# A change to a kernel

A Trainium2 kernel in raw Bass for eight cores. Each change is traced through the code before it is run; then its result is given, and at the end why.

## The inputs

From the reference program:

~~~python
kernel_name = 'mk_seq_postln_d1_jaxref_r4_085bc8'
~~~

The reference program's inputs, by name, type and shape, before any split over the cores:

~~~text
L0_attn_x: float32 [8, 1024, 256]
L0_attn_ln_gamma: float32 [256]
L0_attn_ln_beta: float32 [256]
L0_attn_Wq: float32 [256, 256]
L0_attn_bq: float32 [256]
L0_attn_Wk: float32 [256, 256]
L0_attn_bk: float32 [256]
L0_attn_Wv: float32 [256, 256]
L0_attn_bv: float32 [256]
L0_attn_Wo: float32 [256, 256]
L0_attn_bo: float32 [256]
L0_ffn_W_r: float32 [256, 256]
L0_ffn_W_k: float32 [256, 256]
L0_ffn_W_v: float32 [256, 256]
L0_ffn_mu_r: float32 [256]
L0_ffn_mu_k: float32 [256]
~~~

## The kernel

This version passes the check below. Parts that the changes do not touch are left out, as marked.

~~~python
from contextlib import ExitStack
import concourse.bass as bass
from concourse import mybir
F32 = mybir.dt.float32
F16 = mybir.dt.float16
I32 = mybir.dt.int32
ALU = mybir.AluOpType
ACT = mybir.ActivationFunctionType
AX = mybir.AxisListType
NCORES = 8
P = 128
L, D = 1024, 256
H, DH = 16, 16
HG = 4
NG = H // HG
NT = L // P
CH = 512
CT = CH // P
HALVES = L // CH
KC = D // P
PAIR = DH // 2
ROWS = PAIR * H
FEED = ((0, 2), (2, 4), (4, 6), (6, 7), (7, 8))
FEED_PLACE = ((0, 0), (1, 0), (0, 0), (1, 0), (1, 1))
BEFORE = {2: 0, 3: 1, 4: 1}
NE = len(FEED)
ET = max(t1 - t0 for t0, t1 in FEED)
ST = ET * P
# ... lines 29 to 31 left out
SLOTS = len(QPART)
STACK = SLOTS * DH
SHIFT = 2
HALF = P // 2
PAIRS = H // 2
GP = HG // 2
MROWS = SHIFT * HG
MSCALE = 2.0 ** -14
MASKED, SELECT = -65504.0, 32768.0
TINY = 1e-30
EXPONENT_MASK = 0x7F800000
VW = 32
RING = 4
VECTORS = ("gamma", "beta", "bq", "bk", "bv", "mu_r", "mu_k")
# ... lines 46 to 51 stand in the diff
WARM, WARM_LOADED, WARM_TURNED, WARM_STACKS = 20, 28, 7, 5
EARLY_BANKS = (S1_BANKS[2], ACC, DENSE, S2_BANKS[2], ACC, DENSE, S2_BANKS[2], DENSE)
START = 28.0
EARLY = 3
HUNGRY, STARVED, PATIENCE = 1.1, 0.27, 4.3
FIRST, LAST = ("split", "klow", "qlow", "mload"), ("x2",)
ORDER = {"S": ("12!", "T", "22!", "1!", "2!", "11!", "D!", "P", "12", "D"),
         "P": ("T", "12!", "11!", "P", "22!", "D!", "1!", "12", "D", "2!"),
         "D": ("22!", "D!", "T", "12!", "11!", "1!", "2!", "P", "D", "12")}
def packed(w):
    return [(0, 2), (1, 3)] if w <= CH // 2 else [(0,), (1,), (2,), (3,)]
def first_pass_items(t0, t1):
    out = []
# ... lines 65 to 69 left out
def second_pass_units(t0, t1):
    before, diagonal = list(range(t0)), list(range(t0, t1))
    order = before[:1]
    for j in range(max(t0, t1 - t0)):
        order += diagonal[j:j + 1] + before[1 + j:2 + j]
    return [(j, max(0, j - t0) * P, j >= t0) for j in order]
ITEMS = [first_pass_items(t0, t1) for t0, t1, g in STAGES]
UNITS = [(n, *u) for n, (t0, t1, g) in enumerate(STAGES) for u in second_pass_units(t0, t1)]
WIDTH = [(STAGES[n][1] - STAGES[n][0]) * P - o for n, j, o, _ in UNITS]
FIRST_UNIT = [min(U for U, u in enumerate(UNITS) if u[0] == n) for n in range(NS)]
LAST_UNIT = [max(U for U, u in enumerate(UNITS) if u[0] == n) for n in range(NS)]
DIAGONAL = [U for U, u in enumerate(UNITS) if u[3]]
ENTRIES = [(U, heads) for U in range(len(UNITS)) for heads in packed(WIDTH[U])]
# ... lines 83 to 110 stand in the diff
            (("xk", e), "DVE", 0.38 * tiles), (("kproj", e), "PE", us["PE"]), (("xr", e), "DVE", 0.38 * tiles),
            (("relu", e), "ACT", us["ACT"] + 0.1), (("square", e), "ACT", us["ACT"] + 0.1), (("rproj", e), "PE", us["PE"]),
            (("gate", e), "ACT", us["ACT"] + 0.1), (("kv", e), "PE", us["PE"]), (("ff", e), "DVE", us["DVE"] + 0.1),
            (("z", e), *(("POOL", us["POOL"]) if early else ("DVE", us["DVE"] + 0.1))),
            (("moments2", e), "DVE", 0.5 * tiles), (("rdev2", e), "POOL", 1.4),
            (("ln2", e), *(("ACT", 0.6 * tiles) if early else ("DVE", 0.4 * tiles))), (("out", e), "SP", 0.5)]
    def stage_maximum(n):
        return [(("highest", n), "DVE", 0.2)] * (STAGES[n][0] >= CT) + [
            (("split", n), "POOL", 0.9), (("mturn", n), "PE", 0.1), (("mrow", n), "ACT", 0.1 + 0.12 * (STAGES[n][1] - STAGES[n][0])),
            (("mload", n), "SP", 0.9)]
    landing = {"mload": 2.4, "write": 2.2, "stack": 2.8}
    chains = [[START + 30 + 8 * e, [(("x2", e), "POOL", 1.0 * (FEED[e][1] - FEED[e][0]))]] for e in range(NE)]
    chains += [[START + 4.0, [(("klow", 0), "POOL", 1.3), (("klow", 1), "POOL", 1.3), (("write", "k", 1, 1), "SP", 1.0)]],
# ... lines 124 to 130 left out
        kind = step[0]
# ... lines 132 to 148 left out
    mturn_use, dense_use = {}, {}
    now = START
    for _ in range(200000):
        if not (item < len(items) or piece < len(PIECES) or chains or feed < NE):
            break
        while True:
            able = [c for c in chains if c[1] and c[1][0][1] != "PE" and c[0] <= now and in_turn(c[1][0][0])
                    and (c[1][0][1] != "POOL" or free["POOL"] <= now + 0.1)]
            if not able:
                break
            chain = min(able, key=lambda c: (c[1][0][0][0] in LAST, c[1][0][0][0] not in FIRST, c[0]))
            step, engine, us = chain[1].pop(0)
            ahead.discard(step)
            start = max(free[engine], chain[0])
            free[engine] = start + us
            chain[0] = start + us + (landing.get(step[0], 2.2) if engine == "SP" else 0.15)
            steps.append(step)
            done(step, start, chain[0], chain)
# ... lines 167 to 182 stand in the diff
        first = (item < len(items) and s1_open
                 and all(stacks[u][STAGES[n][2]] <= now for u in range((STAGES[n][1] - 1) // CT + 1)))
        sums = (piece < len(PIECES) and cut.get(PIECES[piece][0], 1e9) <= now
                and (PIECES[piece] != (FIRST_UNIT[UNITS[PIECES[piece][0]][0]], 0) or acc_free <= now))
        U = ENTRIES[entries[entry]][0] if entry < len(ENTRIES) else 0
        second = (entry < len(ENTRIES) and s2_open and shifted[UNITS[U][0]] <= now
                  and (U < RING or LAST_PIECE[U - RING] < piece))
        backlog1, backlog2 = free["DVE"] - now, free["ACT"] - now
        whole1, whole2 = item % 2 == 0, entry % 2 == 0
        both1, both2 = first and whole1 and s1_two, second and whole2 and s2_two
        mixed = first and second
        if mixed and items[item][1] % 2 == entries[entry] % 2:
# ... lines 195 to 212 left out
        if kind_mode != mode:
            at = max(at, max(array) + 0.105)
        mode = kind_mode
        def stream(row, us):
            nonlocal at
            begin = max([at] + (array if row is None else [array[row]]))
            for r in (0, 1) if row is None else (row,):
                array[r] = begin + us
            at = begin + 0.004
            return begin + us
        if pick == "T":
            step = turns[0][1].pop(0)[0]
# ... lines 225 to 232 stand in the diff
                    _, i = items[item]
                    t, half, heads, w, diagonal = ITEMS[n][i]
# ... lines 235 to 241 stand in the diff
                else:
                    U, heads = ENTRIES[entries[entry]]
                    steps.append(("weights", entries[entry]))
                    end = stream(entries[entry] % 2, len(heads) * WIDTH[U] / 2400 + 0.022)
                    free["ACT"] = max(free["ACT"], end + 0.2) + len(heads) * WIDTH[U] / 1200 + 0.05
                    s2_read.append(free["ACT"] + 0.17)
                    entry += 1
                    if entry == len(entries) or ENTRIES[entries[entry]][0] != U:
                        cut[U] = 1e9 if U in DIAGONAL else free["ACT"] + 0.2
                        if U in DIAGONAL:
                            chains.append([free["ACT"] + 0.13, [(("cut", U), "POOL", 0.6)]])
            if len(pick) == 2:
                partner[steps[-2]] = steps[-1]
        elif pick == "P":
            U, k = PIECES[piece]
            steps.append(("pv", U, k))
            end = stream(None, WIDTH[U] / (2 if WIDTH[U] > CH // 2 else 1) * 4 / 2400 + 0.052) + 0.2
            piece += 1
            probs_read.append(end)
            if U == LAST_UNIT[UNITS[U][0]] and piece == LAST_PIECE[U] + 1:
                m = UNITS[U][0]
                chains.append([end, [(("osum", m), "ACT", 0.4), (("oturn", m), "PE", 0.11 * (STAGES[m][1] - STAGES[m][0])),
                                     (("onorm", m), "DVE", 0.5)]])
                acc_free = 1e9
        else:
            chain = fills[0]
            step, _, us = chain[1].pop(0)
# ... lines 269 to 276 stand in the diff
STEPS, PARTNER = attention_order()
# ... lines 278 to 284 stand in the diff
def banks_read(which):
    return {slot: 1 + max(use for s, use in which if s == slot) for slot, _ in which}.items()
def stage_read(n):
    return banks_read([S1_SLOT["max", n, i] for i in range(len(ITEMS[n]))])
def weights_made(U):
    return banks_read([S2_SLOT["weights", i] for i, (V, _) in enumerate(ENTRIES) if V == U])
SECOND_PASS = min(i for i, s in enumerate(STEPS) if s[0] in ("weights", "pv", *READ_BY))
def program(nc, x, vectors, wq, wk, wv, bo, wo, wr, wkk, wvv, cos, sin, out):
    ctx = ExitStack()
    with ctx:
        scope = [ctx]
        def sb(name, shape, dt=F32):
            return scope[-1].enter_context(nc.sbuf_tensor(name, shape, dt))
        def dram(name, shape, dt):
            return nc.dram_tensor(name, shape, dt, kind="Internal").ap()
        def sem(name):
            return ctx.enter_context(nc.semaphore(name))
        banks = [ctx.enter_context(nc.psum_tensor(f"bank{i}", [P, CH], F32)) for i in range(8)]
        q_dram = dram("q_parts", [HALVES, SLOTS, 2, ROWS, CH], F16)
        k_dram = dram("k_parts", [HALVES, SLOTS, 2, ROWS, CH], F16)
        ident = sb("ident", [P, P])
# ... lines 306 to 309 left out
        w_sb = {n: sb(f"w_{n}", [P, KC, D]) for n in weight}
# ... lines 311 to 315 left out
        x_sb = sb("x_sb", [P, NT, D])
# ... lines 317 to 333 left out
        mturn = sb("mturn", [MROWS, 2, CH], F16)
        osum = sb("osum", [P, 2, CH])
        orec = sb("orec", [P, NS, CT * HG])
        y1T = sb("y1T", [P, KC, L + 1])
        NORM0, NORM1, NORM2 = 0, HALVES, HALVES + NE
        stats = sb("stats", [P, HALVES + 2 * NE, CT, 6])
# ... lines 340 to 346 left out
        oattn = sb("oattn", [P, NT, D])
# ... lines 348 to 361 left out
        atT = sb("atT", [P, 2, KC, ST])
        y = sb("y", [P, 2, ET, D])
        y1 = sb("y1", [P, 2, ET, D])
# ... lines 365 to 371 left out
        s_x = [sem(f"x_loaded{i}") for i in range(HALVES + 1)]
        s_vectors, s_bo, s_ones = sem("vectors_loaded"), sem("bo_loaded"), sem("ones_rows_loaded")
        s_w = {n: sem(f"w_{n}_loaded") for n in weight}
        s_table = [sem(f"tables_loaded{u}") for u in range(HALVES)]
        s_written = [sem(f"parts_written{u}") for u in range(HALVES)]
        s_stack = [[sem(f"stack_loaded{u}{g}") for g in range(NG)] for u in range(HALVES)]
        s_mload = [sem(f"max_rows_loaded{n}") for n in range(NS)]
        s_out = [sem(f"out_written{e}") for e in range(NE)]
# ... lines 380 to 382 left out
        s_const, s_ident, s_mask, s_vones = sem("constant_steps"), sem("ident_set"), sem("mask_set"), sem("v_ones_set")
        s_onesrow, s_exponent, s_zero = sem("ones_set"), sem("exponent_set"), sem("zero_set")
        s_maskcopy = sem("mask_copied")
        s_squares, s_boundpart, s_boundsum = sem("weights_squared"), sem("bound_parts"), sem("bound_summed")
        s_bound, s_root, s_scalestep, s_scale = sem("bound_out"), sem("bound_roots"), sem("scale_steps"), sem("scales")
        s_bias, s_biasout, s_doubled, s_x2 = sem("bias_summed"), sem("bias_out"), sem("x_doubled"), sem("x2_made")
        s_stats, s_mv0, s_mv1, s_mv2 = sem("stats"), sem("mean_var0"), sem("mean_var1"), sem("mean_var2")
        s_vare, s_rdev0, s_rdev1, s_rdev2 = sem("var_eps"), sem("rdev0"), sem("rdev1"), sem("rdev2")
        s_xn, s_turned, s_xnT = sem("x_normalised"), sem("x_turned"), sem("xnT_out")
        s_proj = {n: sem(f"{n}_projected") for n in "qk"}
        s_mul = {n: sem(f"{n}_products") for n in "qk"}
        s_rot = {n: sem(f"{n}_rotated") for n in "qk"}
        s_high = {n: sem(f"{n}_high") for n in "qk"}
        s_latetable = sem("late_tables")
        s_halved = sem("vv_halved")
        s_values, s_valuesout = sem("early_values"), sem("early_values_out")
        s_shift, s_negative = sem("norm_shifts"), sem("max_negative")
        s_low = {n: sem(f"{n}_low") for n in "qk"}
        s1_filled = [sem(f"first_scores{s}") for s in range(N1)]
        s1_read = [sem(f"first_scores_read{s}") for s in range(N1)]
        s2_filled = [sem(f"second_scores{s}") for s in range(N2)]
        s2_read = [sem(f"weights_made{s}") for s in range(N2)]
        s_highest, s_mhighpart, s_split = sem("highest"), sem("max_high_part"), sem("max_split")
# ... lines 406 to 411 stand in the diff
            slot, use = S1_SLOT[step]
            return s1_filled[slot], use + 1
        def read(step):
            slot, use = S1_SLOT[step]
# ... lines 416 to 421 stand in the diff
            return bank_of(step)[:, 0:width(step[1]) * KC].rearrange("p (k t) -> p k t", k=KC)
        def projected(n, c):
            return banks[(S1_BANKS if n == "k" else S2_BANKS)[c]]
        def tokens(u):
            return slice(u * CH, (u + 1) * CH)
        def step_tokens(e, shift=0):
            return slice(FEED[e][0] * P + shift, FEED[e][1] * P + shift)
        def step_tiles(e):
            return slice(*FEED[e])
        def tiles_of(e):
            return FEED[e][1] - FEED[e][0]
        def width(e):
            return tiles_of(e) * P
        def tiled(buffer, e):
            b, t = FEED_PLACE[e]
            return buffer[:, b, t:t + tiles_of(e)]
        def turned(buffer, e):
            b, t = FEED_PLACE[e]
            return buffer[:, b, :, t * P:t * P + width(e)]
        with nc.Block() as block:
            @block.sync
            def _(sp):
                def load_weight(n):
                    sp.dma_start(w_sb[n][:, :, :], weight[n].rearrange("(k p) n -> p k n", p=P)).then_inc(s_w[n], 16)
                def load_x(i, t0, t1):
                    sp.dma_start(x_sb[:, t0:t1, :], x[t0 * P:t1 * P].rearrange("(t p) d -> p t d", p=P)).then_inc(s_x[i], 16)
# ... lines 448 to 450 left out
                def write_part(n, u, part):
                    made = (s_high, s_low)[part][n]
                    kept, which = (q_dram, QPART) if n == "q" else (k_dram, KPART)
                    held = [s for s in range(SLOTS) if which[s] == part]
# ... lines 455 to 492 left out
                for step in STEPS:
# ... lines 494 to 498 left out
                    elif kind == "mload":
                        n = step[1]
                        t0, t1, g = STAGES[n]
                        slot, use = S1_SLOT["mturn", n]
                        sp.wait_ge(s1_read[slot], use + 1)
# ... lines 504 to 515 left out
            def _(pool):
                constant = [0]
                def link(ins):
                    constant[0] += 1
                    ins.then_inc(s_const, 1)
                    pool.wait_ge(s_const, constant[0])
                variances = [0]
                def reciprocal_deviation(norm, i, tiles, moments, done):
                    n = norm + i
                    pool.wait_ge(moments, i + 1)
# ... lines 526 to 585 left out
                pool.memset(y1T[:, :, 0:1], 0.0).then_inc(s_zero, 1)
                pool.wait_ge(s_w["vv"], 16)
                pool.tensor_scalar(w_sb["vv"][:, :, :], w_sb["vv"][:, :, :], 0.5, 1.0, ALU.mult, ALU.mult).then_inc(s_halved, 1)
                for step in STEPS:
                    kind = step[0]
                    if kind == "cut":
                        U = step[1]
                        for slot, number in weights_made(U):
                            pool.wait_ge(s2_read[slot], number)
# ... lines 595 to 607 left out
                    elif kind == "split":
                        n = step[1]
                        t0, t1, g = STAGES[n]
# ... lines 611 to 613 left out
                        else:
                            for slot, number in stage_read(n):
                                pool.wait_ge(s1_read[slot], number)
# ... lines 617 to 628 left out
                    elif kind == "z" and step[1] < EARLY:
                        e = step[1]
                        pool.wait_ge(*read(("kv", e)))
                        pool.tensor_tensor(tiled(z, e), tiled(z, e), tiled(y1, e), ALU.add).then_inc(s_z[e], 1)
                    elif kind == "x2":
# ... lines 634 to 639 left out
                        pool.tensor_tensor(tokens_e, tokens_e, bias[:, :].unsqueeze(1).to_broadcast([P, tiles_of(e), D]),
                                           ALU.add).then_inc(s_x2, 1)
                    elif kind == "dx" and step[1] < EARLY:
                        e = step[1]
                        pool.wait_ge(*read(("yturn", e)))
                        pool.wait_ge(s_zero, 1)
                        if e in BEFORE:
                            pool.wait_ge(s_xr, BEFORE[e] + 1)
# ... lines 648 to 650 left out
            def _(dve):
                counted = [0]
                def moments(norm, i, src, tiles, done):
                    n = norm + i
                    for t in range(tiles):
                        ins = dve.bn_stats(stats[:, n, t, :], src[:, t, :])
                    counted[0] += 1
                    ins.then_inc(s_stats, 1)
                    dve.wait_ge(s_stats, counted[0])
                    for t in range(tiles):
                        ins = dve.bn_aggr(mv[:, n, t, :], stats[:, n, t, :])
                    ins.then_inc(done, 1)
                def normalise(norm, i, src, dst, tiles, moments_done, rdev_done, done):
                    n = norm + i
                    dve.wait_ge(moments_done, i + 1)
                    dve.wait_ge(rdev_done, i + 1)
                    for t in range(tiles):
                        ins = dve.tensor_scalar(dst[:, t, :], src[:, t, :], mv[:, n, t, 0:1], rdev[:, n, t:t + 1],
                                                ALU.subtract, ALU.mult)
                    ins.then_inc(done, 1)
                def products(n, u, c):
                    bank = projected(n, c)
                    b = col[:, BQ if n == "q" else BK, c:c + 1]
                    dve.wait_ge(s_proj[n], 2 * u + c + 1)
                    for table, dst in ((late_cos[n] if u else cos_sb[:, tokens(u)], mulc),
                                       (late_sin[n] if u else sin_sb[:, tokens(u)], muls)):
                        ins = dve.scalar_tensor_tensor(out=dst[:, c, :], in0=bank[:, :], scalar=b, in1=table[:, :],
                                                       op0=ALU.add, op1=ALU.mult)
                    ins.then_inc(s_mul[n], 1)
# ... lines 680 to 738 left out
                for step in STEPS:
                    kind = step[0]
                    if kind == "max":
                        n, i = step[1:]
                        t0, t1, g = STAGES[n]
                        t, half, heads, w, diagonal = ITEMS[n][i]
                        slot, use = S1_SLOT[step]
                        bank = banks[S1_BANKS[slot]]
# ... lines 747 to 749 left out
                        tiles, number = t1 - t0, len(heads)
                        at = (heads[0] % 2 * GP + heads[0] // 2) * tiles + t - t0
                        dve.tensor_reduce(mx[:, n % 2, half, at:at + tiles * (number - 1) + 1:tiles],
                                          bank[:, 0:number * w].rearrange("p (h w) -> p h w", h=number), AX.X, ALU.max)\
                           .then_inc(s1_read[slot], 1)
                    elif kind == "highest":
                        n = step[1]
                        t0, t1, g = STAGES[n]
                        m = HG * (t1 - t0)
                        for slot, number in stage_read(n):
                            dve.wait_ge(s1_read[slot], number)
# ... lines 761 to 764 left out
                    elif kind == "onorm":
                        n = step[1]
                        t0, t1, g = STAGES[n]
                        tiles = t1 - t0
                        dve.wait_ge(*filled(("oturn", n)))
                        by_query = bank_of(("oturn", n))[:, 0:tiles * P].rearrange("p (t h w) -> p t h w", h=HG, w=VW)
                        reciprocal = orec[:, n, 0:tiles * HG].rearrange("p (t h) -> p t h", h=HG)
                        dve.reciprocal(reciprocal, by_query[:, :, :, DH]).then_inc(s_orec, 1)
                        dve.wait_ge(s_orec, n + 1)
                        dve.tensor_tensor(oattn[:, t0:t1, g * HG * DH:(g + 1) * HG * DH]
                                          .rearrange("p t (h d) -> p t h d", h=HG), by_query[:, :, :, 0:DH],
                                          reciprocal.unsqueeze(3).to_broadcast([P, tiles, HG, DH]), ALU.mult)\
                           .then_inc(s1_read[S1_SLOT["oturn", n][0]], 1)
                    elif kind == "y":
                        e = step[1]
                        dve.wait_ge(*filled(("oproj", e)))
                        dve.wait_ge(s_x2, e + 1)
                        if e in BEFORE:
                            dve.wait_ge(s_y1[BEFORE[e]], 1)
                        dve.tensor_tensor(tiled(y, e), x_sb[:, step_tiles(e), :], rows(("oproj", e)), ALU.add)\
# ... lines 785 to 798 stand in the diff
                        dve.wait_ge(s_xr, BEFORE[e] + 1)
                        dve.tensor_tensor(turned(dx, e), y1T[:, :, step_tokens(e, 1)],
                                          y1T[:, :, step_tokens(e)], ALU.subtract).then_inc(s_dx[e], 1)
                    elif kind in ("xk", "xr"):
                        e = step[1]
                        dst, mu, used, made = (xk, MU_K, "kproj", s_xk) if kind == "xk" else (xr, MU_R, "rproj", s_xr)
                        dve.wait_ge(s_dx[e], 1)
                        if e in BEFORE:
                            dve.wait_ge(*filled((used, BEFORE[e])))
                        for k in range(KC):
                            ins = dve.scalar_tensor_tensor(out=turned(dst, e)[:, k, :], in0=turned(dx, e)[:, k, :],
                                                           scalar=col[:, mu, k:k + 1], in1=y1T[:, k, step_tokens(e)],
                                                           op0=ALU.mult, op1=ALU.add)
                        ins.then_inc(made, 1)
                    elif kind == "ff":
                        e = step[1]
                        dve.wait_ge(*filled(("kv", e)))
                        dve.wait_ge(*read(("rproj", e)))
                        if e in BEFORE:
                            dve.wait_ge(s_zo[BEFORE[e]], 1)
                        dve.scalar_tensor_tensor(out=tiled(z, e), in0=tiled(r_sb, e), scalar=1.0,
                                                 in1=rows(("kv", e)), op0=ALU.add, op1=ALU.mult)\
                           .then_inc(s1_read[S1_SLOT["kv", e][0]], 1)
                    elif kind == "z" and step[1] >= EARLY:
                        e = step[1]
                        dve.wait_ge(*read(("kv", e)))
                        dve.tensor_tensor(tiled(z, e), tiled(z, e), tiled(y1, e), ALU.add).then_inc(s_z[e], 1)
# ... lines 826 to 829 left out
                    elif kind == "ln2" and step[1] >= EARLY:
                        e = step[1]
                        if e in BEFORE:
                            dve.wait_ge(s_out[BEFORE[e]], 16)
                        normalise(NORM2, e, tiled(z, e), tiled(zo, e), tiles_of(e), s_mv2, s_rdev2, s_zo[e])
            @block.scalar
            def _(act):
# ... lines 837 to 841 left out
                def normalise(norm, i, src, dst, tiles, shifts, done):
                    n = norm + i
                    act.wait_ge(s_shift, shifts)
                    for t in range(tiles):
                        ins = act.activation(dst[:, t, :], src[:, t, :], ACT.Identity, bias=shift[:, n, t:t + 1],
                                             scale=rdev[:, n, t:t + 1])
                    ins.then_inc(done, 1)
# ... lines 849 to 853 left out
                def high(n, u):
                    sigma = 1.0 if u else scale[:, 0:1] if n == "q" else scale[:, 1:2]
                    act.wait_ge(s_scale, 1)
                    for c in range(2):
                        act.wait_ge(s_rot[n], 2 * u + c + 1)
                        act.activation(parts[n][:, u, 0, c], rot[n][:, c, :], ACT.Identity, scale=sigma).then_inc(s_high[n], 1)
                def values_out(t):
                    act.wait_ge(s_values, t + 1)
                    act.activation(v_pad[:, t, :, 0:DH], banks[EARLY_BANKS[t]][:, 0:D].rearrange("p (h d) -> p h d", h=H),
                                   ACT.Identity).then_inc(s_valuesout, 1)
# ... lines 864 to 880 left out
                act.activation(bias[:, :], banks[S2_BANKS[2]][:, 0:D], ACT.Identity).then_inc(s_biasout, 1)
# ... lines 882 to 891 left out
                for step in STEPS:
                    kind = step[0]
                    if kind == "weights":
# ... lines 895 to 901 left out
                        act.activation(probs[:, U % RING, heads[0]:heads[-1] + 1:2, 0:w],
                                       banks[S2_BANKS[slot]][:, 0:w * len(heads)]
                                       .rearrange("p (h t) -> p h t", h=len(heads)), ACT.Exp).then_inc(s2_read[slot], 1)
                    elif kind == "ln1" and step[1] < EARLY:
                        e = step[1]
                        act.wait_ge(s_rdev1, e + 1)
                        if e in BEFORE:
                            act.wait_ge(s_z[BEFORE[e]], 1)
                            act.wait_ge(*filled(("yturn", BEFORE[e])))
                        normalise(NORM1, e, tiled(y, e), tiled(y1, e), tiles_of(e), shifts_made["rdev1", e], s_y1[e])
                    elif kind == "ln2" and step[1] < EARLY:
                        e = step[1]
                        act.wait_ge(s_rdev2, e + 1)
                        if e in BEFORE:
                            act.wait_ge(s_out[BEFORE[e]], 16)
                        normalise(NORM2, e, tiled(z, e), tiled(zo, e), tiles_of(e), shifts_made["rdev2", e], s_zo[e])
                    elif kind == "mrow":
                        n = step[1]
                        w = (STAGES[n][1] - STAGES[n][0]) * P
                        slot, use = S1_SLOT["mturn", n]
                        act.wait_ge(s1_filled[slot], use + 1)
                        if n >= 2:
                            act.wait_ge(s_mload[n - 2], MLOADED)
                        act.activation(mturn[:, n % 2, 0:w], banks[S1_BANKS[slot]][0:MROWS, 0:w // 2].bitcast(F16),
                                       ACT.Identity).then_inc(s1_read[slot], 1)
                    elif kind == "osum":
                        n = step[1]
                        w = (STAGES[n][1] - STAGES[n][0]) * P
                        act.wait_ge(s_pv, LAST_PIECE[LAST_UNIT[n]] + 1)
# ... lines 931 to 936 stand in the diff
                        if e == 0:
                            act.wait_ge(s_written[1], WRITTEN)
                            act.wait_ge(s_values, NT)
                        if e in BEFORE:
                            act.wait_ge(*filled(("oproj", BEFORE[e])))
                        act.activation(turned(atT, e), turned_rows(("aturn", e)), ACT.Identity)\
                           .then_inc(s1_read[S1_SLOT["aturn", e][0]], 1)
                    elif kind == "y1T":
                        e = step[1]
                        act.wait_ge(*filled(("yturn", e)))
                        act.activation(y1T[:, :, step_tokens(e, 1)], turned_rows(("yturn", e)), ACT.Identity)\
                           .then_inc(s1_read[S1_SLOT["yturn", e][0]], 1)
                    elif kind == "relu":
                        e = step[1]
                        act.wait_ge(*filled(("kproj", e)))
                        if e in BEFORE:
                            act.wait_ge(*filled(("kv", BEFORE[e])))
                        act.activation(turned(ka, e), turned_rows(("kproj", e)), ACT.Relu)\
                           .then_inc(s1_read[S1_SLOT["kproj", e][0]], 1)
                    elif kind == "square":
                        e = step[1]
                        act.wait_ge(*read(("kproj", e)))
                        act.activation(turned(ka, e), turned(ka, e), ACT.Square).then_inc(s_ka, 1)
                    elif kind == "gate":
                        e = step[1]
                        act.wait_ge(*filled(("rproj", e)))
                        if e in BEFORE:
                            act.wait_ge(*read(("kv", BEFORE[e])))
                        act.activation(tiled(r_sb, e), rows(("rproj", e)), ACT.Tanh, scale=0.5)\
                           .then_inc(s1_read[S1_SLOT["rproj", e][0]], 1)
            @block.tensor
            def _(pe):
                def turn(u):
                    pe.wait_ge(s_xn, u + 1)
                    for k in range(KC):
                        for t in range(CT):
                            ins = pe.transpose(banks[(ACC, DENSE)[k]][:, t * P:(t + 1) * P], xn[:, t, k * P:(k + 1) * P], ident[:, :])
                        ins.then_inc(s_turned, 1)
                def project(n, u, c):
                    bank = projected(n, c)
                    for k in range(KC):
                        ins = pe.matmul(bank[:, :], w_sb[n][:, k, c * P:(c + 1) * P], xnT[:, u, k, :],
                                        start=(k == 0), stop=(k == KC - 1))
                    ins.then_inc(s_proj[n], 1)
                def rows_times(bank, src, w, tiles=ET):
                    for t in range(tiles):
                        for k in range(KC):
                            ins = pe.matmul(bank[:, t * D:(t + 1) * D], src[:, k, t * P:(t + 1) * P], w_sb[w][:, k, :],
                                            start=(k == 0), stop=(k == KC - 1))
                    return ins
                def values(t):
# ... lines 988 to 992 left out
                    rows_times(banks[b], xnT[:, u, :, at * P:(at + 1) * P], "v", 1).then_inc(s_values, 1)
# ... lines 994 to 1041 left out
                def opened(step):
                    slot, use = S1_SLOT[step]
                    if use:
                        pe.wait_ge(s1_read[slot], use)
                    return bank_of(step)
                def fill_done(step):
                    return s1_filled[S1_SLOT[step][0]]
                stacks, masked = set(), []
                def open_scores(step):
                    if step[0] == "max":
# ... lines 1052 to 1063 left out
                        if use:
                            pe.wait_ge(s1_read[slot], use)
                    else:
# ... lines 1067 to 1077 left out
                        if use:
                            pe.wait_ge(s2_read[slot], use)
# ... lines 1080 to 1084 left out
                def first_scores(step, k):
# ... lines 1086 to 1089 left out
                    if k < number:
                        pair = STAGES[n][2] * GP + heads[k] // 2
                        ins = pe.matmul(banks[S1_BANKS[slot]][:, k * w:(k + 1) * w],
# ... lines 1093 to 1095 left out
                    else:
                        j = k - number
                        area = banks[S1_BANKS[slot]][:, 0:number * w].rearrange("p (h w) -> p h w", h=number)
                        ins = pe.matmul(area[:, :, w - P + j * HALF:w], mask[base:base + HALF, 0, j, :],
# ... lines 1100 to 1102 left out
                    if k == matmuls(step) - 1:
                        ins.then_inc(s1_filled[slot], 1)
                def second_scores(step, k):
# ... lines 1106 to 1108 left out
                    t0, t1, g = STAGES[n]
# ... lines 1110 to 1112 left out
                    ins = pe.matmul(banks[S2_BANKS[slot]][:, k * w:(k + 1) * w],
                                    k_st[base:base + STACK + SHIFT, pair, j * P:(j + 1) * P],
                                    q_st[base:base + STACK + SHIFT, pair, t0 * P + o:t1 * P], start=True, stop=True)
                    if k == len(heads) - 1:
                        ins.then_inc(s2_filled[slot], 1)
# ... lines 1118 to 1120 left out
                def keep_awake():
                    for base, bank in ((0, S2_BANKS[2]), (HALF, ACC)):
                        ins = pe.matmul(banks[bank][:, :], q_st[base:base + STACK, 0, 0:P], k_st[base:base + STACK, 0, 0:CH],
                                        start=True, stop=True, skip_group_check=True)
                        if bank != ACC:
                            ins.then_inc(s_awake, 1)
                            awake[0] += 1
                begun = set()
                for step in STEPS:
# ... lines 1130 to 1146 left out
                    elif kind == "mturn":
# ... lines 1148 to 1150 left out
                        pe.wait_ge(s1_read[slot], use)
                        for t in range(STAGES[n][1] - STAGES[n][0]):
                            ins = pe.transpose(banks[S1_BANKS[slot]][0:MROWS, t * P // 2:(t + 1) * P // 2].bitcast(F16),
                                               mparts[:, t * MROWS:(t + 1) * MROWS], ident16[:, :])
                        ins.then_inc(s1_filled[slot], 1)
                    elif kind == "pv":
# ... lines 1157 to 1164 left out
                        if part == 0:
                            pe.wait_ge(s_valuesout, j + 1)
                            for slot, made in weights_made(U):
                                pe.wait_ge(s2_read[slot], made)
                            if diagonal:
                                pe.wait_ge(s_cut, DIAGONAL.index(U) + 1)
                        for h in range(HG):
                            ins = pe.matmul(banks[ACC][VW * h:VW * (h + 1), o + part * w:o + (part + 1) * w],
                                            v_pad[:, j, g * HG + h, :], probs[:, U % RING, h, part * w:(part + 1) * w],
                                            start=first, stop=U == LAST_UNIT[n], skip_group_check=True)
                        ins.then_inc(s_pv, 1)
                    elif kind == "oturn":
                        n = step[1]
                        pe.wait_ge(s_osum, n + 1)
                        bank = opened(step)
                        for t in range(STAGES[n][1] - STAGES[n][0]):
                            ins = pe.transpose(bank[:, t * P:(t + 1) * P], osum[:, n % 2, t * P:(t + 1) * P], ident[:, :])
                        ins.then_inc(fill_done(step), 1)
                    elif kind == "aturn":
                        e = step[1]
                        for n in range(READY[e] + 1):
# ... lines 1186 to 1196 stand in the diff
                        rows_times(opened(step), turned(atT, e), "o", tiles_of(e)).then_inc(fill_done(step), 1)
                    elif kind == "yturn":
                        e = step[1]
                        pe.wait_ge(s_y1[e], 1)
                        bank = opened(step)
                        for k in range(KC):
                            for t in range(tiles_of(e)):
                                at = k * width(e) + t * P
                                ins = pe.transpose(bank[:, at:at + P], tiled(y1, e)[:, t, k * P:(k + 1) * P], ident[:, :])
                        ins.then_inc(fill_done(step), 1)
                    elif kind == "kproj":
                        e = step[1]
                        pe.wait_ge(s_xk, e + 1)
                        pe.wait_ge(s_w["kk"], 16)
                        bank = opened(step)
                        for m in range(KC):
                            for k in range(KC):
                                ins = pe.matmul(bank[:, m * width(e):(m + 1) * width(e)], w_sb["kk"][:, k, m * P:(m + 1) * P],
                                                turned(xk, e)[:, k, :], start=(k == 0), stop=(k == KC - 1))
                        ins.then_inc(fill_done(step), 1)
                    elif kind == "rproj":
# ... lines 1218 to 1220 left out
                        rows_times(opened(step), turned(xr, e), "r", tiles_of(e)).then_inc(fill_done(step), 1)
                    elif kind == "kv":
# ... lines 1223 to 1225 left out
                        rows_times(opened(step), turned(ka, e), "vv", tiles_of(e)).then_inc(fill_done(step), 1)
# ... lines 1227 to 1261 left out
~~~

## The check

Each version is built for the chip and then run in the instruction-level simulator with its race detector on. The run must end, and the outputs must be finite and agree with the reference within bounds. A version can fail by a data race, a semaphore race, a deadlock, NaN or inf, wrong values, a read of memory that it has not written, or a refusal by the build. The simulator fills memory that was never written with NaN and refuses most reads of bytes that still belong to an earlier tile.

## Change 1, to the kernel above

~~~diff
--- before.py
+++ after.py
@@ -46,6 +46,7 @@
 GAMMA, BETA, BQ, BK, BV, MU_R, MU_K = range(len(VECTORS))
 S1_BANKS, S2_BANKS, ACC, DENSE = (0, 1, 2, 7), (3, 4, 5), 6, 7
 N1, N2 = len(S1_BANKS), len(S2_BANKS)
+HELD = N1 - 1
 STAGES = [(t0, t1, g) for t0, t1 in ((0, CT), (CT, CT + ET), (CT + ET, NT)) for g in range(NG)]
 NS = len(STAGES)
 HALF_STAGES = sum(t0 < CT for t0, t1, g in STAGES)
@@ -83,28 +84,42 @@
 PIECES = [(U, k) for U in range(len(UNITS)) for k in range(2 if WIDTH[U] > CH // 2 else 1)]
 LAST_PIECE = [max(i for i, p in enumerate(PIECES) if p[0] == U) for U in range(len(UNITS))]
 READY = [max(n for n, (t0, t1, g) in enumerate(STAGES) if t0 < FEED[e][1] <= t1) for e in range(NE)]
-READ_BY = {"oturn": "onorm", "aturn": "atT", "oproj": "y", "yturn": "y1T", "kproj": "relu", "rproj": "gate",
+LAST_TILES = NE - EARLY
+FIRST_LAST = FEED[EARLY][0]
+READ_BY = {"aturn0": "atT0", "oturn": "onorm", "aturn": "atT", "oproj": "y", "yturn": "y1T", "kproj": "relu", "rproj": "gate",
            "kv": "ff"}
+EARLY_HEADS = [n for n, (t0, t1, g) in enumerate(STAGES) if t0 == FIRST_LAST and g < NG // 2]
+def rotates(step):
+    return step[0] in ("max", "mturn", *READ_BY) and not (step[0] == "oproj" and step[1] >= EARLY)
 def attention_order():
     steps, partner = [], {}
     issue, mode, array = START, "S", [START, START]
     free = dict.fromkeys(("DVE", "ACT", "POOL", "SP"), START)
     stacks = [[START + 1.0 * g for g in range(NG)], [1e9] * NG]
     shifted, normed = [1e9] * NS, [1e9] * NS
-    s1_read, s2_read = [], []
+    s1_read, s1_slot, s2_read = [START] * N1, -1, []
+    half_begun, half_done = False, False
+    def next_slot(slot):
+        slot = (slot + 1) % N1
+        return (slot + 1) % N1 if slot == HELD and item == len(items) else slot
     cut, probs_read, acc_free = {}, [], START
     items = [(n, i) for n in range(NS) for i in range(len(ITEMS[n]))]
     entries = list(range(len(ENTRIES)))
     item, entry, piece, feed = 0, 0, 0, 0
     ahead = set()
+    early_heads = [(("aturn0", EARLY), "PE", 0.11 * LAST_TILES), (("atT0", EARLY), "ACT", 0.4),
+                   (("oproj0", EARLY), "PE", 0.44 * 2 * LAST_TILES)]
     def feed_forward(e):
         tiles = FEED[e][1] - FEED[e][0]
         wide = {"PE": 0.88, "ACT": 0.21, "DVE": 0.27, "POOL": 0.52}
         us = {k: v * tiles for k, v in wide.items()}
         early = e < EARLY
-        return [
-            (("aturn", e), "PE", 0.22 * tiles), (("atT", e), "ACT", us["ACT"] + 0.1), (("oproj", e), "PE", us["PE"]),
-            (("y", e), "DVE", us["DVE"] + 0.1), (("moments1", e), "DVE", 0.5 * tiles), (("rdev1", e), "POOL", 1.4),
+        begin = [(("aturn", e), "PE", 0.22 * tiles), (("atT", e), "ACT", us["ACT"] + 0.1), (("oproj", e), "PE", us["PE"]),
+                 (("y", e), "DVE", us["DVE"] + 0.1)]
+        if not early:
+            begin = [(("aturn", e), "PE", 0.11 * tiles), (("atT", e), "ACT", 0.25), (("oproj", e), "PE", 0.44 * tiles)]
+        return begin + [
+            (("moments1", e), "DVE", 0.5 * tiles), (("rdev1", e), "POOL", 1.4),
             (("ln1", e), *(("ACT", 0.6 * tiles) if early else ("DVE", 0.4 * tiles))),
             (("yturn", e), "PE", 0.22 * tiles), (("y1T", e), "ACT", us["ACT"] + 0.1),
             (("dx", e), *(("POOL", us["POOL"]) if early else ("DVE", us["DVE"] + 0.1))),
@@ -167,16 +182,21 @@
             if step[0] == "osum":
                 acc_free = chain[0]
         chains = [c for c in chains if c[1]]
-        if feed < NE and normed[READY[feed]] <= now and not any(c[1][-1][0] == ("out", BEFORE.get(feed)) for c in chains):
+        if not half_begun and item == len(items) and feed > 1 and ("oproj", 1) not in ahead and all(
+                normed[n] <= now for n in EARLY_HEADS):
+            chains.append([now, early_heads])
+            half_begun = True
+        if feed < NE and normed[READY[feed]] <= now and (feed < EARLY or half_done) and not any(c[1][-1][0] == ("out", BEFORE.get(feed)) for c in chains):
             chains.append([now, feed_forward(feed)])
             ahead |= {step for step, *_ in chains[-1][1]}
             feed += 1
         waiting = [c for c in chains if c[1][0][1] == "PE" and c[0] <= now and in_turn(c[1][0][0])]
         turns = [c for c in waiting if c[1][0][0][0] == "mturn"]
-        fills = [c for c in waiting if c[1][0][0][0] != "mturn"]
+        fills = [c for c in waiting if c[1][0][0][0] != "mturn" and (c[1][0][0][0] != "oproj0" or s1_read[HELD] <= now)]
         fills.sort(key=lambda c: (c[1][0][0][0] != "oturn", c[0]))
-        s1_open = len(s1_read) < N1 or s1_read[-N1] <= now
-        s1_two = len(s1_read) < N1 - 1 or s1_read[1 - N1] <= now
+        slot = next_slot(s1_slot)
+        s1_open = s1_read[slot] <= now
+        s1_two = s1_read[next_slot(slot)] <= now
         s2_open = len(s2_read) < N2 or s2_read[-N2] <= now
         s2_two = len(s2_read) < N2 - 1 or s2_read[1 - N2] <= now
         n = items[item][0] if item < len(items) else 0
@@ -225,8 +245,8 @@
             steps.append(step)
             end = stream(None, 0.06 * (STAGES[step[1]][1] - STAGES[step[1]][0])) + 0.2
             turns[0][0] = end
-            mturn_use[step[1]] = len(s1_read)
-            s1_read.append(1e9)
+            s1_slot = mturn_use[step[1]] = next_slot(s1_slot)
+            s1_read[s1_slot] = 1e9
         elif kind_mode == "S":
             for which in pick:
                 if which == "1":
@@ -235,7 +255,8 @@
                     steps.append(("max", n, i))
                     end = stream(i % 2, len(heads) * (w + diagonal * 192) / 2400 + 0.022)
                     free["DVE"] = max(free["DVE"], end + 0.2) + len(heads) * w / 960 + 0.068
-                    s1_read.append(free["DVE"] + 0.15)
+                    s1_slot = next_slot(s1_slot)
+                    s1_read[s1_slot] = free["DVE"] + 0.15
                     item += 1
                     if item == len(items) or items[item][0] != n:
                         chains.append([free["DVE"] + 0.12, stage_maximum(n)])
@@ -269,8 +290,10 @@
             ahead.discard(step)
             steps.append(step)
             chain[0] = stream(None, us) + 0.2
-            dense_use[step] = len(s1_read)
-            s1_read.append(1e9)
+            if rotates(step):
+                s1_slot = dense_use[step] = next_slot(s1_slot)
+                s1_read[s1_slot] = 1e9
+            half_done = half_done or step[0] == "oproj0"
         issue = at
         now = max(now, at, min(array) - 0.05)
     return steps, partner
@@ -278,7 +301,18 @@
 def slots(kinds, number):
     which = [s for s in STEPS if s[0] in kinds]
     return {s: (k % number, k // number) for k, s in enumerate(which)}
-S1_SLOT = slots(("max", "mturn", *READ_BY), N1)
+def rotation():
+    last = max(i for i, s in enumerate(STEPS) if s[0] == "max")
+    out, uses, slot = {}, [0] * N1, -1
+    for i, s in enumerate(STEPS):
+        if rotates(s):
+            slot = (slot + 1) % N1
+            if slot == HELD and i > last:
+                slot = (slot + 1) % N1
+            out[s] = slot, uses[slot]
+            uses[slot] += 1
+    return out, uses[HELD]
+S1_SLOT, HELD_USES = rotation()
 S2_SLOT = slots(("weights",), N2)
 FIRST_MAX = {n: next(s for s in STEPS if s[0] == "max" and s[1] == n) for n in range(NS)}
 FIRST_WEIGHTS = next(s for s in STEPS if s[0] == "weights")
@@ -406,6 +440,7 @@
         s_awake = sem("kept_awake")
         s_cut, s_pv = sem("diagonal_cut"), sem("values_summed")
         s_osum, s_orec, s_onorm = sem("sums_out"), sem("sums_reciprocal"), sem("attention_normalised")
+        s_held = sem("last_projections")
         s_xk, s_xr, s_ka = sem("xk"), sem("xr"), sem("ka")
         s_y1, s_dx, s_z, s_zo = ([sem(f"{n}{e}") for e in range(NE)] for n in ("y1", "dx", "z", "zo"))
         def filled(step):
@@ -416,6 +451,10 @@
             return s1_read[slot], use + 1
         def bank_of(step):
             return banks[S1_BANKS[S1_SLOT[step][0]]]
+        held = banks[S1_BANKS[HELD]][:, :].rearrange("p (t d) -> p t d", d=D)
+        def held_tile(e):
+            t = FEED[e][0] - FIRST_LAST
+            return held[:, t:t + 1, :]
         def rows(step):
             return bank_of(step)[:, 0:width(step[1]) * KC].rearrange("p (t d) -> p t d", d=D)
         def turned_rows(step):
@@ -785,14 +824,17 @@
                            .then_inc(s1_read[S1_SLOT["oproj", e][0]], 1)
                     elif kind == "moments1":
                         e = step[1]
-                        dve.wait_ge(*read(("oproj", e)))
-                        moments(NORM1, e, tiled(y, e), tiles_of(e), s_mv1)
+                        if e < EARLY:
+                            dve.wait_ge(*read(("oproj", e)))
+                        else:
+                            dve.wait_ge(s_held, e - EARLY + 1)
+                        moments(NORM1, e, tiled(y, e) if e < EARLY else held_tile(e), tiles_of(e), s_mv1)
                     elif kind == "ln1" and step[1] >= EARLY:
                         e = step[1]
                         if e in BEFORE:
                             dve.wait_ge(s_z[BEFORE[e]], 1)
                             dve.wait_ge(*filled(("yturn", BEFORE[e])))
-                        normalise(NORM1, e, tiled(y, e), tiled(y1, e), tiles_of(e), s_mv1, s_rdev1, s_y1[e])
+                        normalise(NORM1, e, held_tile(e), tiled(y1, e), tiles_of(e), s_mv1, s_rdev1, s_y1[e])
                     elif kind == "dx" and step[1] >= EARLY:
                         e = step[1]
                         dve.wait_ge(*read(("yturn", e)))
@@ -931,6 +973,16 @@
                         if n >= 2:
                             act.wait_ge(*filled(("oturn", n - 2)))
                         act.activation(osum[:, n % 2, 0:w], banks[ACC][:, 0:w], ACT.Identity).then_inc(s_osum, 1)
+                    elif kind == "atT0":
+                        act.wait_ge(*filled(("aturn0", EARLY)))
+                        act.wait_ge(*filled(("oproj", BEFORE[EARLY])))
+                        act.activation(atT[:, 1, 0, 0:LAST_TILES * P], bank_of(("aturn0", EARLY))[:, 0:LAST_TILES * P], ACT.Identity)\
+                           .then_inc(s1_read[S1_SLOT["aturn0", EARLY][0]], 1)
+                    elif kind == "atT" and step[1] >= EARLY:
+                        e = step[1]
+                        act.wait_ge(*filled(("aturn", e)))
+                        act.activation(turned(atT, e)[:, 1, :], bank_of(("aturn", e))[:, 0:P], ACT.Identity)\
+                           .then_inc(s1_read[S1_SLOT["aturn", e][0]], 1)
                     elif kind == "atT":
                         e = step[1]
                         act.wait_ge(*filled(("aturn", e)))
@@ -1186,11 +1238,37 @@
                             if STAGES[n][0] <= FEED[e][0] < STAGES[n][1]:
                                 pe.wait_ge(*read(("oturn", n)))
                         bank = opened(step)
+                        if e >= EARLY:
+                            pe.transpose(bank[:, 0:P], oattn[:, FEED[e][0], P:2 * P], ident[:, :]).then_inc(fill_done(step), 1)
+                            continue
                         for k in range(KC):
                             for t in range(tiles_of(e)):
                                 at = k * width(e) + t * P
                                 ins = pe.transpose(bank[:, at:at + P], oattn[:, FEED[e][0] + t, k * P:(k + 1) * P], ident[:, :])
                         ins.then_inc(fill_done(step), 1)
+                    elif kind == "aturn0":
+                        for n in EARLY_HEADS:
+                            pe.wait_ge(*read(("oturn", n)))
+                        bank = opened(step)
+                        for t in range(LAST_TILES):
+                            ins = pe.transpose(bank[:, t * P:(t + 1) * P], oattn[:, FIRST_LAST + t, 0:P], ident[:, :])
+                        ins.then_inc(fill_done(step), 1)
+                    elif kind == "oproj0":
+                        if HELD_USES:
+                            pe.wait_ge(s1_read[HELD], HELD_USES)
+                        pe.wait_ge(s_x2, NE)
+                        for t in range(LAST_TILES):
+                            pe.matmul(held[:, t, :], ident[:, :], x_sb[:, FIRST_LAST + t, :], start=(t == 0), stop=False,
+                                      skip_group_check=True)
+                        pe.wait_ge(*read(("aturn0", EARLY)))
+                        for t in range(LAST_TILES):
+                            pe.matmul(held[:, t, :], atT[:, 1, 0, t * P:(t + 1) * P], w_sb["o"][:, 0, :], start=False, stop=False,
+                                      skip_group_check=True)
+                    elif kind == "oproj" and step[1] >= EARLY:
+                        e = step[1]
+                        pe.wait_ge(*read(("aturn", e)))
+                        pe.matmul(held[:, FEED[e][0] - FIRST_LAST, :], turned(atT, e)[:, 1, :], w_sb["o"][:, 1, :], start=False,
+                                  stop=True, skip_group_check=True).then_inc(s_held, 1)
                     elif kind == "oproj":
                         e = step[1]
                         pe.wait_ge(*read(("aturn", e)))
~~~

### Trace

1. The diff in order.
 - Constants: `HELD = 3`, so `S1_BANKS[3]` = bank 7. `READ_BY` gains aturn0/atT0.
 - New `EARLY_HEADS` and `rotates`.
 - Scheduler: `s1_read` becomes a per-slot list. It gains `early_heads`, and the late feed steps wait for `half_done`.
 - `rotation()` replaces `slots` for S1 and skips slot 3 after the last max.
 - New semaphore `s_held`, view `held` of bank 7 as `[P, 2, 256]`, and `held_tile`.
 - DVE: `moments1` and `ln1` of e = 3, 4 read `held_tile` in PSUM. The late `y` steps disappear.
 - ACT: `atT0` fills atT buffer 1, k = 0; the late `atT` fills k = 1.
 - PE: short late `aturn`, new `aturn0` and `oproj0`, and a late `oproj` into bank 7.

2. Constants by hand. NE = 5 and EARLY = 3, so LAST_TILES = 2 and FIRST_LAST = 6. STAGES has 12 entries; t0 = 6 gives n = 8..11, so EARLY_HEADS = [8, 9]. READY[3] and READY[4] are both 11. Heads are written by `onorm` to columns g*64 to (g+1)*64, so g = 0, 1 fill 0:128 and g = 2, 3 fill 128:256. `aturn0` takes `0:P` of tiles 6 and 7 after `read(("oturn", n))` for 8 and 9. The late `aturn` takes `P:2 * P` after 8..11. Both halves are covered.

3. Do the slots still work? `rotation()` gives each rotating step its slot and a per-slot use count, and `opened` waits `s1_read[slot]` for `use`. Slot 3 is unused after the last max. `oproj0` is scheduled only after `item == len(items)`, so every use of slot 3 precedes it, and it waits `s1_read[HELD]` for `HELD_USES`. Each use has one counted reader, so the bank is free then. In the scheduler `next_slot` is evaluated before `item += 1`, so the last max may still take slot 3, as `rotation()` allows with `i > last`. The counts agree. The body of `done`, which writes the list, is left out.

4. Is the accumulation in bank 7 correct? `oproj0` issues an identity matmul of x tile 6 with `start=True`, which clears the bits of the whole 2 KiB bank and writes columns 0:256. Tile 7 follows with `start=False`: its bits are clear, so it overwrites columns 256:512. This is the first of the two idioms the Trainium skill (PSUM page) allows for two groups in a bank. Then k = 0 adds to both, and the late `oproj` adds k = 1 to one tile each. Nothing else writes bank 7 in between: `keep_awake` uses banks 5 and 6, and rotation skips slot 3. The value x + attention·Wo equals the old `y`.

5. Is x complete at that read? `pe.wait_ge(s_x2, NE)` waits for 5, and each of five x2 steps increments once. Could that wait block for ever? The x2 chains become ready at START + 30 + 8e, so at most START + 62. The first pass alone needs about 16·36·128 / 960 ≈ 77 us of DVE time, so the x2 steps are due on Pool before `oproj0`. Nothing in x2 is shown to depend on the late chain.

6. atT reuse. `atT0` writes `atT[:, 1, 0, 0:256]` and waits `filled(("oproj", 1))`, since BEFORE[3] = 1; that is the reader of buffer 1. `("oproj", 1)` rotates, so it has a slot. The late `atT` writes `turned(atT, e)[:, 1, :]`, shape [128, 128], at columns 0:128 for e = 3 and 128:256 for e = 4. It follows `atT0` on ACT, because feed 3 requires `half_done`. The late `oproj` waits `read(("aturn", e))`. The order closes.

7. Removed waits. The late `y` waited for x2, now on PE, and for `s_y1[1]`, which protected the `y` buffer that e = 3 and 4 no longer use. `ln1` keeps its waits on `s_z[1]` and yturn 1 before writing y1. `bn_stats` and `tensor_scalar` with one PSUM tensor input are legal on VectorE, and `held_tile` is [128, 1, 256], so `src[:, 0, :]` is in bounds. The `continue` in `aturn` belongs to the STEPS loop and follows the increment, so the fill is signalled.

8. Who touches bank 7 from `oproj` 3 onward? PE for e = 3 writes `held[:, 0, :]` and increments `s_held` to 1. DVE then runs `dve.wait_ge(s_held, e - EARLY + 1)`, that is `s_held >= 1`, and `bn_stats` reads columns 0:256 of bank 7. Later `ln1` 3 reads them again. PE for e = 4 waits only `pe.wait_ge(*read(("aturn", e)))`, an ACT increment from `atT` 4, then writes `held[:, 1, :]`, columns 256:512 of the same bank 7 on all 128 partitions.

9. Does anything order that write against the DVE reads of tile 6? `aturn` 4 waits for oturn reads 8..11, which `aturn` 3 also waited for, and for its own rotating slot, whose earlier reader is not `moments1` 3 or `ln1` 3, since those free no S1 slot. `atT` 4 on ACT waits only for `aturn` 4. So the wait chain to `oproj` 4 holds neither `moments1` 3 nor `ln1` 3. `s_held >= 1` orders DVE only behind `oproj` 3. The scheduler's left-out `in_turn` can shape STEPS, but an order across engines needs a wait.

10. Do disjoint columns rescue it? The Trainium skill (PSUM page) says a TensorE write and a VectorE read in one bank and 32-partition quadrant at the same time raise a collision even at disjoint columns. All four quadrants are shared here. The old code gave each `oproj` a rotating bank of its own, read after it was filled, so this overlap is new. Both late chains become ready together (READY is 11 for both, BEFORE is 1 for both), so `oproj` 4 falls close to `moments1` 3 in time.

11. Weighing. Slots, accumulation, x2 and atT reuse close on printed waits. What stays open is bank 7: the PE matmul of `oproj` 4 against DVE's `bn_stats` and `ln1` reads of `held_tile(3)`, unordered on every schedule by semaphore. The bytes are disjoint, so a check that looked only at bytes would let it through; a check by bank would report it first. The forecast is a PSUM bank conflict in the race detector.

Verdict before the run: it fails with a data race (chance of passing: 27 in 100).

### Result

The version failed with a data race.

~~~text
PsumBankConflict: PSUM bank conflict (core 0): DVE READ(bank7) and the earlier PE WRITE(bank7) both use PSUM bank 7, partitions 0-31, and nothing orders them: the earlier instruction is PE instruction #1290 and engine DVE is only synchronized with PE instructions through #1289.
Prior Instruction I-3994 :  PE Matmult wait:S[first_scores_read1]>=52 out=[dt.float32@bank7_set+256:[[512, 128], [1, 256]]] in=[dt.float32@w_o_set+256:[[512, 128], [1, 256]], dt.float32@atT_set+896:[[1024, 128], [1, 128]]] start_tensor_calc=False stop_tensor_calc=True tile_size=(128, 128) tile_position=(0, 0)  update:S[last_projections]++1
Current Instruction I-1164 : DVE BNStats wait:S[last_projections]>=1 out=[dt.float32@stats_set+120:[[288, 128], [1, 6]]] in=[dt.float32@bank7_set:[[512, 128], [1, 256]]]  update:S[stats]++1
~~~

## Trying a fix

Steps 8 to 10 found this fault. PE #1290 is `oproj` 4, writing `bank7_set+256` and raising `last_projections` to 2; the `BNStats` I-1164 is `moments1` 3, which waits only for 1. Waiting for both projections also covers `ln1` 3.

~~~diff
--- before.py
+++ after.py
@@ -828,5 +828,5 @@
                             dve.wait_ge(*read(("oproj", e)))
                         else:
-                            dve.wait_ge(s_held, e - EARLY + 1)
+                            dve.wait_ge(s_held, LAST_TILES)
                         moments(NORM1, e, tiled(y, e) if e < EARLY else held_tile(e), tiles_of(e), s_mv1)
                     elif kind == "ln1" and step[1] >= EARLY:
~~~

With `LAST_TILES` = 2, DVE reads bank 7 only after both `oproj` writes, and no later PE write uses that bank. The new risk is a deadlock, if `oproj` 4 depended on `moments1` 3. The message lists the PE write as the earlier access, so it most likely needs nothing from that read. A fault hidden behind the first, in left-out lines or in the `oproj0` accumulation, is what remains. Chance of passing: 85 in 100.

The patched version passed the check.

The run confirms that the message is gone and that the longer wait does not deadlock; the patched version was not run on a chip. The patch cures the fault: both late projections now precede every DVE read of `held`. It gives up the overlap of `moments1` 3 with `oproj` 4, which the bank rule forbids anyway. The early projection into bank 7 stays.

## Why change 1 failed

The rule that decides the case is on the Trainium skill's PSUM page and in the message: two engines in one bank and quadrant collide even at disjoint columns. Before the change each late `oproj` had a rotating bank, which `y` read after the fill and which `opened` reused only after that read. By that page a chip is at risk when the two overlap in time: error status 1004 and wrong data read.

The trace in hindsight. The right cause was reached, by steps 8 to 10: the unequal waits, no chain from `moments1` 3 to `oproj` 4, and the bank rule. The result settles the doubt of step 9 about `in_turn`: nothing orders the pair. Step 11 claims too much for `ln1` 3 with "on every schedule": where `moments1` 4 comes before `ln1` 3 on DVE, its wait for `s_held >= 2` already puts that read behind `oproj` 4, and the message shows only the `bn_stats` read. Recounted, EARLY_HEADS [8, 9], LAST_TILES 2 and columns 0:256 and 256:512 hold. The patched version shows that the parts argued in steps 4 to 7 hide no other failure in the simulator. Step 3 leaned on the left-out `done`; step 5's timing of x2 was an estimate.

To carry over. When two accumulation groups share a PSUM bank and its quadrants but finish at separate semaphore counts, check that a reader on another engine is ordered against every matmul into them, not just those of its own columns: either the reader waits for the other group's matmul, or that matmul waits for the reader.
